# A change to a kernel

A Trainium2 kernel in raw Bass. Each change is traced through the code before it is run; then its result is given, and at the end why.

## The inputs

From the reference program:

~~~python
kernel_name = 'mk_macaron_d1_jaxref_r4_c60d41'
~~~

The reference program's inputs, by name, type and shape:

~~~text
L0_attn_x: float32 [16, 512, 256]
L0_attn_Wq: float32 [256, 256]
L0_attn_bq: float32 [256]
L0_attn_Wk: float32 [256, 256]
L0_attn_bk: float32 [256]
L0_attn_Wv: float32 [256, 256]
L0_attn_bv: float32 [256]
L0_attn_W0: float32 [256, 256]
L0_attn_b0: float32 [256]
L0_ffn_W_base: float32 [256, 256]
L0_ffn_b_base: float32 [256]
L0_ffn_W_enc: float32 [8, 256, 64]
L0_ffn_b_enc: float32 [8, 64]
L0_ffn_W_dec: float32 [8, 64, 256]
L0_ffn_b_dec: float32 [8, 256]
L0_ffn_W_down: float32 [8, 256, 64]
L0_ffn_b_down: float32 [8, 64]
L0_ffn_W_up: float32 [8, 64, 256]
L0_ffn_b_up: float32 [8, 256]
L0_ffn_connected_idx: int32 [8]
~~~

## The kernel

This version passes the check below. Parts that the changes do not touch are left out, as marked.

~~~python
from contextlib import ExitStack
import numpy as np
# ... lines 3 to 8 stand in the diff
ACT = mybir.ActivationFunctionType
AX = mybir.AxisListType
B, S, D = 16, 512, 256
H, HD = 16, 16
N, R = 8, 64
T = S // 128
C = D // 128
G = H // 4
NP = N // 2
# ... lines 18 to 23 left out
GT = D + 1 + R
CONST = dict(ident=128, half=N, less=N, cos=C * S, sin=C * S)
def constants():
    inv = (np.float32(1.0) / np.float32(10000.0) ** (np.arange(0, D, 2, dtype=np.float32) / np.float32(D)))
    ang = np.arange(S, dtype=np.float32)[:, None] * inv.astype(np.float32)[None, :]
    d = np.arange(D)
    cos = np.cos(ang)[:, d // 2].T.reshape(C, 128, S)
    sin = (np.sin(ang)[:, d // 2].T * np.where(d % 2, 1.0, -1.0)[:, None]).reshape(C, 128, S)
    n = np.arange(N)
    half = (np.arange(128)[:, None] // R == n[None, :] % 2)
    rows = [np.eye(128), half, np.tile(n - N, (128, 1)), *cos, *sin]
    return np.concatenate([r.astype(np.float32) for r in rows], axis=1)
class Batch:
    def __init__(self, number, odd):
        self.number, self.odd = number, odd % 2
    def __add__(self, d):
        return Batch(self.number + d, self.odd + d)
    def __sub__(self, d):
        return self + (-d)
def final(b):
# ... lines 44 to 49 stand in the diff
    def at(self, b, event):
        value = (b.number * self.per + event + 1) * self.unit
        return self.sem, max(value, 0) if isinstance(value, int) else value
QK = (("qk", 0, (15, 1)), ("ro1", 0, (16, 0)), ("ro2", 0, (17, 0)), ("ro3", 0, (18, 0)),
      ("ro1", 1, (17, 0)), ("ro2", 1, (18, 1)), ("ro3", 1, (19, 1)),
      ("qk", 2, (19, 0)), ("ro1", 2, (19, 1)), ("ro2", 2, (20, 1)), ("ro3", 2, (21, 1)),
      ("qk", 3, (20, 0)), ("ro1", 3, (20, 1)), ("ro2", 3, (22, 0)), ("ro3", 3, (23, 0)))
def schedule(do, i, now, old, new, load):
    p, n = i - 1, i + 1
    def step(name, *args):
        if name in do:
            do[name](*args)
    def dense(s, half):
        at = (s, half)
        if new and at == (16, 0): step("qk", n, 1)
        if now and half == 0 and s in (4, 8, 12, 16): step("mt", i, s // 4 - 1)
# ... lines 66 to 73 stand in the diff
            if at == (10, 0): step("zs", p, 1)
            for k, when in ((0, (13, 0)), (1, (14, 0)), (2, (16, 1)), (3, (17, 0))):
                if at == when:
                    step("gr", p, 1, k, 0)
                    step("gr", p, 1, k, 1)
            if at == (18, 0):
                step("cost", p, 1)
                step("pick", p, 1)
            if at == (21, 0): step("dn", p, 1)
        if new:
            if at == (0, 0): step("en", n, 0, 0)
            if at == (0, 1): step("en", n, 0, 1)
            if at == (1, 1): step("en", n, 0, 2)
            if at == (2, 0): step("en", n, 0, 3)
            if at == (2, 0): step("zs", n, 0)
            if at == (2, 1): step("gr", n, 0, 0, 0)
            if at == (3, 0): step("gr", n, 0, 0, 1)
            if at == (3, 1): step("gr", n, 0, 1, 0)
            if at == (4, 0):
                step("gr", n, 0, 1, 1)
# ... lines 94 to 101 stand in the diff
            if at == (11, 0): step("up", n, 0, 0)
            if at == (11, 1): step("st", n, 2, 0)
            if at == (12, 0): step("up", n, 0, 1)
            if at == (12, 1):
                step("st", n, 2, 1)
                step("rs", n, 2)
            if at == (13, 1):
                step("lx", n, 2, 0)
                step("lx", n, 2, 1)
            if at == (15, 0):
                step("tr", n, 2, 0)
                step("tr", n, 2, 1)
# ... lines 114 to 116 left out
        if old:
            if at == (1, 0): step("op", p, 1)
            if at == (1, 0): step("st", p, 1, 0)
            if at == (1, 1):
                step("st", p, 1, 1)
                step("rs", p, 1)
            if at == (3, 1): step("lx", p, 1, 0)
            if at == (4, 0): step("lx", p, 1, 1)
# ... lines 125 to 131 left out
        if old:
            if at == (22, 0): step("up", p, 1, 0)
            if at == (22, 1):
                step("up", p, 1, 1)
                step("store", p)
        if load:
            if at == (12, 1): step("load", i + 2)
            if at == (17, 0): step("st", i + 2, 0, 0)
            if at == (17, 1):
                step("st", i + 2, 0, 1)
                step("rs", i + 2, 0)
            if at == (18, 1):
                step("lx", i + 2, 0, 0)
                step("lx", i + 2, 0, 1)
        if at == (23, 0) and new:
            step("va", n, 0)
            step("va", n, 1)
        if at == (23, 1):
            if now: step("ot", i)
# ... lines 151 to 156 stand in the diff
                if 5 <= s < 21: step("s2", i, s - 5, half)
                if s < 16: step("s1", i, s, half)
                if s in (3, 7, 11, 15) and half: step("ms", i, s // 4)
                if 6 <= s < 22 and half == (s < 21): step("pv", i, s - 6)
            dense(s, half)
# ... lines 162 to 168 stand in the diff
    def one(i, number, odd):
        schedule(do, Batch(number, odd), now=0 <= i < B, old=1 <= i <= B, new=i + 1 < B, load=i + 2 < B)
    def known(i):
        one(i, i, i)
    for i in (-1, 0, 1):
        known(i)
    trips = (B - 4) // 2
# ... lines 176 to 178 left out
    for i in range(2 + 2 * trips, B + 1):
        known(i)
def macaron(nc, x_in, Wq, bq, Wk, bk, Wv, bv, W0, b0, W_base, b_base, W_enc, b_enc, W_dec, b_dec, W_down, b_down,
            W_up, b_up, connected_idx, const, out):
    with ExitStack() as ctx:
        def sb(name, shape, dt=F32):
            return ctx.enter_context(nc.sbuf_tensor(name, shape, dt))
        def sem(name):
# ... lines 187 to 194 stand in the diff
        bqk = sb("bqk", [128, 2, C])
        bd_t = sb("bd_t", [R, N])
        bd_sum = sb("bd_sum", [128, N])
        bdec = sb("bdec", [128, C, N])
        bv_bc, b0_bc = sb("bv_bc", [128, D]), sb("b0_bc", [128, D])
        be3 = sb("be3", [3, N * R], BF16)
        ones3 = sb("ones3", [3, 128], BF16)
        ones = sb("ones", [128, 128])
        cst = sb("cst", [128, sum(CONST.values())])
        ident_b = sb("ident_b", [128, 128], BF16)
        cidx = sb("cidx", [128, N])
        power = sb("power", [128, T, 1])
        ofs, v = 0, {}
        for name, width in CONST.items():
            v[name] = cst[:, ofs:ofs + width]
            ofs += width
        ident = v["ident"]
        xin = sb("xin", [128, T, D])
        x1 = [sb(f"x1_{o}", [128, T, D]) for o in range(2)]
# ... lines 214 to 222 stand in the diff
        loss = [sb(f"loss{f}", [128, N]) for f in range(2)]
        tiny = [sb(f"tiny{f}", [128, 4]) for f in range(2)]
# ... lines 225 to 234 stand in the diff
        stack = [[sb(f"stack{o}{a}", [KB + 2, H, S], BF16) for a in range(2)] for o in range(2)]
        va = sb("va", [128, T, H, 32])
        mx = sb("mx", [128, 2, 4 * T])
# ... lines 238 to 247 stand in the diff
        bank1, bank2, bank_o = ps[:, 0:2, :], ps[:, 2:4, :], ps[:, 4, :]
        late, early = ps[:, 5, :], [ps[:, 6, :], ps[:, 7, :]]
        def dense_bank(b, f, x):
            return late if f == 1 and not final(b) else early[x % 2]
        op_full = sig("op_full", 2)
        tr_full = [sig(f"tr_full{s}", C) for s in range(3)]
        en_full = [sig(f"en_full{f}", T) for f in range(2)]
        gr_full = [sig(f"gr_full{f}", NP) for f in range(2)]
# ... lines 256 to 260 left out
        mt_full = sig("mt_full", G)
        nt_full = sig("nt_full", T)
        ot_full = sig("ot_full", C)
        x_loaded = sig("x_loaded", 1, 16)
        stored = sig("stored", 1, 16)
        st_done = [sig(f"st_done{s}", T) for s in range(3)]
        mv_done = [sig(f"mv_done{s}", T) for s in range(3)]
# ... lines 268 to 273 stand in the diff
        z_step = [sig(f"z_step{f}", 5) for f in range(2)]
# ... lines 275 to 281 stand in the diff
        qb_done = sig("qb_done", 4)
        sh_done = sig("sh_done", 4)
        cos_done = sig("cos_done", 4)
        sin_done = sig("sin_done", 4)
        rope_done = sig("rope_done", 4)
        hi_done = sig("hi_done", 4)
        rest_done = sig("rest_done", 4)
        mi_done = sig("mi_done", 4)
        lo_done = sig("lo_done", 4)
# ... lines 291 to 303 left out
        rz_done = sig("rz_done", T)
        on_done = sig("on_done", T)
        oT_done = sig("oT_done", C)
        x2_done = sig("x2_done", 2)
        passed = sem("passed")
        s_first = sem("s_first")
        s_rest = sem("s_rest")
# ... lines 311 to 316 stand in the diff
        s_dec = sem("s_dec")
        s_ready = sem("s_ready")
        FIRST_LOADS, REST_LOADS = 8, 18
        block = ctx.enter_context(nc.Block())
        @block.sync
        def _(sp):
            x_view = x_in.rearrange("b (t p) d -> b p t d", p=128)
            o_view = out.rearrange("b (t p) d -> b p t d", p=128)
            def load(b):
                sp.wait_ge(*up_done[0].at(b - 1, 1))
                sp.dma_start(xin[:], x_view[b.number]).then_inc(x_loaded.sem, 16)
            def bring(signal, dst, src):
                sp.dma_start(dst, src).then_inc(signal, 16)
            enter(dict(load=load))
            with nc.allow_non_contiguous_dma(reason="small bias columns, once"):
                tables = CONST["ident"] + CONST["half"] + CONST["less"]
                bring(s_first, cst[:, 0:tables], const[:, 0:tables])
                bring(s_first, x1[0][0:1, 0:2, :],
                      b_enc.rearrange("(o a) r -> o a r", o=1).rearrange("o (a b) r -> o a (b r)", a=2))
# ... lines 336 to 342 stand in the diff
                for c in range(C):
                    bring(s_rest, wd_all[:, c], W_down[:, 128 * c:128 * c + 128, :].rearrange("n p r -> p n r"))
                    bring(s_rest, bqk[:, 0, c:c + 1], bq[128 * c:128 * c + 128].unsqueeze(1))
                    bring(s_rest, bqk[:, 1, c:c + 1], bk[128 * c:128 * c + 128].unsqueeze(1))
                bring(s_rest, wu_all[0:R], W_up.rearrange("n r d -> r n d"))
# ... lines 348 to 354 stand in the diff
                    bring(s_rest, w[:], a.rearrange("(c p) n -> p c n", p=128))
                bring(s_rest, bv_bc[:], bv.partition_broadcast(128))
                bring(s_rest, b0_bc[:], b0.partition_broadcast(128))
            def store(b):
                sp.wait_ge(*up_done[1].at(b, 1))
                sp.dma_start(o_view[b.number], x2[:]).then_inc(stored.sem, 16)
            def maxima(b, g):
# ... lines 362 to 365 left out
            def stack_up(b, k):
                sp.wait_ge(*lo_done.at(b, k))
# ... lines 368 to 370 left out
                for j, part in enumerate((Q_PARTS, K_PARTS)[k % 2]):
                    sp.dma_start(stack[b.odd][k % 2][HD * j:HD * j + HD, 8 * (k // 2):8 * (k // 2) + 8, :],
                                 scratch[b.odd][k][:, :, part, :].rearrange("h d n -> d h n")).then_inc(stacked[k].sem, 16)
            walk(sp, dict(load=load, store=store, mt=maxima, ro3=stack_up))
            sp.wait_ge(*stored.at(Batch(B - 1, 1), 0))
        @block.tensor
        def _(pe):
            def s1(b, hd, half):
# ... lines 379 to 393 left out
            def pv(b, n):
# ... lines 395 to 400 left out
                for a in range(4):
                    last = pe.matmul(bank_o[32 * a:32 * a + 32, :], va[:, t, 4 * g + a, :], pr[:, n % 2, a, :],
                                     start=(t == 0), stop=(t == T - 1))
                last.then_inc(pv_done.sem, 1)
            def maxima(b, g):
# ... lines 406 to 408 left out
                elif g == 1:
                    pe.wait_ge(*h_done[1].at(b - 1, 1))
                elif g == 2:
                    pe.wait_ge(*h_done[1].at(b - 1, T - 1))
                else:
                    pe.wait_ge(*r_done[1].at(b - 1, 1))
                pe.wait_ge(*mxl_done.at(b, g))
                pe.transpose(bank[0:32, 0:64].bitcast(BF16), mx2[:, g % 2, :, :].rearrange("p a b -> p (a b)"),
                             ident_b[:]).then_inc(mt_full.sem, 1)
            def transposed(b, s, c):
                bank = dense_bank(b, s, c)
                pe.wait_ge(*xn_done[s].at(b, T - 1))
                if s == 0:
                    pe.wait_ge(*va_done.at(b - 1, c))
# ... lines 423 to 428 stand in the diff
            def encode(b, f, t):
# ... lines 430 to 435 stand in the diff
                if f and t == 2 and not final(b):
# ... lines 437 to 444 stand in the diff
                late_f = f and not final(b)
                if part == 1:
                    pass
                elif p == 0:
                    pe.wait_ge(*h_done[f].at(b, T - 1))
                elif late_f or p >= 2:
                    pe.wait_ge(*r_done[f].at(b, p - (1 if late_f else 2)))
# ... lines 452 to 461 stand in the diff
                    last.then_inc(gr_full[f].sem, 1)
            def cost(b, f):
                bank = dense_bank(b, f, 0)
                pe.wait_ge(*z_step[f].at(b, 4))
                pe.wait_ge(*zm_done[f].at(b, 0))
                pe.matmul(bank[:, 0:N], ones[:], zt[f][:, 0, :], start=True, stop=False)
                pe.matmul(bank[:, 0:N], ones[:], z[f][:], start=False, stop=True).then_inc(cost_full[f].sem, 1)
            def down(b, f):
# ... lines 470 to 479 stand in the diff
                if half == 1:
                    pe.wait_ge(*(up_done[1].at(b, 0) if f and not final(b) else mid_done[f].at(b, 0)))
                elif f:
                    pe.wait_ge(*mid_done[1].at(b, 0))
# ... lines 484 to 493 stand in the diff
                if k == 0:
                    pe.wait_ge(*xT_done[2].at(b, C - 1))
                elif k >= 2:
# ... lines 497 to 503 stand in the diff
                pe.wait_ge(*qb_done.at(b, 2 + half))
# ... lines 505 to 511 stand in the diff
                bank = early[t % 2]
                if t >= 2:
                    pe.wait_ge(*on_done.at(b, t - 2))
                elif not final(b):
                    pe.wait_ge(*qb_done.at(b + 1, 2 + t))
                if t == 0:
                    pe.wait_ge(*raw_done.at(b, G - 1))
                for g in range(G):
                    last = pe.transpose(bank[:, 128 * g:128 * g + 128], raw[:, g, 128 * t:128 * t + 128], ident)
                last.then_inc(nt_full.sem, 1)
            def out_transposed(b):
                for c in range(C):
                    bank = early[c]
# ... lines 525 to 527 left out
                    for t in range(T):
                        last = pe.transpose(bank[:, 128 * t:128 * t + 128], on[:, t, 128 * c:128 * c + 128], ident)
                    last.then_inc(ot_full.sem, 1)
            def out_project(b, half):
                bank = late
                pe.wait_ge(*(x2_done.at(b, 0) if half else up_done[1].at(b - 1, 1)))
                if half == 0:
                    pe.wait_ge(*oT_done.at(b, C - 1))
                for t in range(2 * half, 2 * half + 2):
                    for c in range(C):
                        last = pe.matmul(bank[:, D * (t % 2):D * (t % 2) + D], oT[:, c, 128 * t:128 * t + 128],
                                         w_0[:, c, :], start=(c == 0), stop=(c == C - 1))
                last.then_inc(op_full.sem, 1)
# ... lines 541 to 547 stand in the diff
            last.then_inc(s_wt, 1)
            enter(do)
# ... lines 550 to 562 stand in the diff
            act.wait_ge(s_parts, 1)
            for n in range(3):
                act.dma_start(be3[n:n + 1, :], parts[0][0:1, n, :]).then_inc(s_row, 16)
            def s2(b, n, half):
                if half == 0:
                    act.wait_ge(*pv_done.at(b, n - 2))
                for a in range(2 * half, 2 * half + 2):
                    act.wait_ge(*s2_full.at(b, 4 * n + a))
                    act.activation(pr[:, n % 2, a, :], bank2[:, a % 2, :], ACT.Exp, scale=SCALE).then_inc(ex_done.sem, 1)
            def pv(b, n):
                g, t = divmod(n, T)
                if t == T - 1:
# ... lines 575 to 577 left out
                    act.copy(raw[:, g, :], bank_o).then_inc(raw_done.sem, 1)
            def maxima(b, g):
                bank = late
                act.wait_ge(*mt_full.at(b, g))
                act.wait_ge(*mq_done[g % 2].at(b, g // 2 - 1))
                act.copy(mT[:, g % 2, :], bank[0:32, 0:64].bitcast(BF16)).then_inc(mT_done.sem, 1)
            def transposed(b, s, c):
                if s < 2:
# ... lines 586 to 611 stand in the diff
                act.wait_ge(*lo_done.at(b, k - 2))
                if initial(b):
                    act.wait_ge(s_rest, 16 * REST_LOADS)
                act.activation(qb[k % 2][:], bank, ACT.Identity, bias=bqk[:, k % 2, k // 2:k // 2 + 1])\
                   .then_inc(qb_done.sem, 1)
            def high(b, k):
                act.wait_ge(*(put_done[k - 2].at(b, 0) if k >= 2 else put_done[k + 2].at(b - 1, 0)))
                act.wait_ge(*rope_done.at(b, k))
                act.copy(parts[k % 2][:, 0, :], qb[k % 2][:]).then_inc(hi_done.sem, 1)
            def middle(b, k):
                act.wait_ge(*rest_done.at(b, k))
                act.copy(parts[k % 2][:, 1, :], qb[k % 2][:]).then_inc(mi_done.sem, 1)
            def out_transposed(b):
                for c in range(C):
# ... lines 626 to 628 left out
                    act.copy(oT[:, c, :], early[c]).then_inc(oT_done.sem, 1)
            do = dict(s2=s2, pv=pv, mt=maxima, tr=transposed, en=encode, dn=down, qk=project,
                           ro2=high, ro3=middle, ot=out_transposed)
            enter(do)
            walk(act, do)
        @block.vector
        def _(dve):
            steps = [0]
            def link(ins):
                steps[0] += 1
                ins.then_inc(s_v, 1)
                dve.wait_ge(s_v, steps[0])
            def s1(b, hd, half):
# ... lines 642 to 645 left out
            def split_maxima(b, g):
# ... lines 647 to 650 left out
                dve.tensor_tensor(mx2[:, g % 2, 1, :], mx[:, g % 2, :], mx2[:, g % 2, 0, :], ALU.subtract)\
                   .then_inc(mxl_done.sem, 1)
            def statistics(b, s, half):
                src = (xin, x2, x1[b.odd])[s]
                dve.wait_ge(*(x_loaded.at(b, 0), x2_done.at(b, half), up_done[0].at(b, half))[s])
                for t in range(2 * half, 2 * half + 2):
                    dve.bn_stats(stats[s][:, t, :], src[:, t, :]).then_inc(st_done[s].sem, 1)
                for t in range(2 * half, 2 * half + 2):
                    dve.wait_ge(*st_done[s].at(b, t))
                    dve.sem_inc(passed, 1)
                    dve.bn_aggr(mv[s][:, t, :], stats[s][:, t, :]).then_inc(mv_done[s].sem, 1)
            def normalise(b, s, half):
                src = (xin, x2, x1[b.odd])[s]
                if half == 0:
                    if s == 2:
                        dve.wait_ge(*oT_done.at(b - 2, C - 1))
                    dve.wait_ge(*rs_done[s].at(b, 0))
# ... lines 668 to 673 stand in the diff
                if p == 0:
                    dve.wait_ge(*zm_done[f].at(b - 1, 0))
                bank = dense_bank(b, f, p)
                dve.wait_ge(*gr_full[f].at(b, p))
                dve.tensor_tensor_reduce(bank[:, 0:GT], bank[:, 0:GT], gram_w[:, p, :], 1.0, 0.0, ALU.mult, ALU.add,
                                         r[f][:, p:p + 1]).then_inc(r_done[f].sem, 1)
                if p == NP - 1:
                    dve.wait_ge(*r_done[f].at(b, NP - 1))
                    dve.tensor_tensor(z[f][:].rearrange("p (a e) -> p a e", e=2), r[f][:].unsqueeze(2).to_broadcast([128, NP, 2]),
                                      v["half"].rearrange("p (a e) -> p a e", e=2), ALU.mult).then_inc(zm_done[f].sem, 1)
            def cost(b, f):
                bank = dense_bank(b, f, 0)
                dve.wait_ge(*cost_full[f].at(b, 0))
                dve.tensor_copy(loss[f][:], bank[:, 0:N]).then_inc(loss_done[f].sem, 1)
            def choose(b, f):
                step, t = pick[f], tiny[f]
# ... lines 690 to 703 left out
            def up(b, f, half):
                bank = dense_bank(b, f, half)
# ... lines 706 to 708 left out
                dve.scalar_tensor_tensor(out=dst[:, q, :], in0=bank.rearrange("p (t d) -> p t d", d=D), scalar=0.5,
                                         in1=src[:, q, :], op0=ALU.mult, op1=ALU.add).then_inc(up_done[f].sem, 1)
            def values(b, half):
                if half == 0:
                    dve.wait_ge(*pv_done.at(b - 1, G * T - 1))
                bank = early[half]
                dve.wait_ge(*va_full.at(b, half))
                dve.tensor_tensor(va[:, 2 * half:2 * half + 2, :, 0:HD], bank.rearrange("p (t h d) -> p t h d", t=2, d=HD),
                                  bv_bc[:].rearrange("p (h d) -> p h d", d=HD).unsqueeze(1).to_broadcast([128, 2, H, HD]),
                                  ALU.add).then_inc(va_done.sem, 1)
            def swap(b, k):
                dve.wait_ge(*qb_done.at(b, k))
                dve.sem_inc(passed, 1)
                dve.stream_shuffle(qs[k % 2][:], qb[k % 2][:], [e ^ 1 for e in range(32)]).then_inc(sh_done.sem, 1)
                dve.wait_ge(*sh_done.at(b, k))
                dve.tensor_tensor(qs[k % 2][:], qs[k % 2][:], v["sin"][:, S * (k // 2):S * (k // 2) + S], ALU.mult).then_inc(sin_done.sem, 1)
            def low(b, k):
                dve.wait_ge(*mi_done.at(b, k))
                dve.tensor_tensor(parts[k % 2][:, 2, :], qb[k % 2][:], parts[k % 2][:, 1, :], ALU.subtract)\
                   .then_inc(lo_done.sem, 1)
            def natural(b, t):
# ... lines 730 to 732 left out
                rows = early[t % 2].rearrange("p (h e) -> p h e", e=32)
# ... lines 734 to 736 left out
                                  rz[:, t % 2, :].unsqueeze(2).to_broadcast([128, H, HD]), ALU.mult).then_inc(on_done.sem, 1)
            def out_project(b, half):
                if half == 0:
                    dve.wait_ge(*stored.at(b - 1, 0))
                    dve.wait_ge(*b0_done.at(b, 0))
                bank = late
                dve.wait_ge(*op_full.at(b, half))
# ... lines 744 to 750 stand in the diff
            link(dve.memset(ones[:], 1.0))
            link(dve.memset(ones3[:], 1.0))
# ... lines 753 to 759 stand in the diff
            link(dve.tensor_copy(parts[0][0:1, 1, :], be_rest))
# ... lines 761 to 774 stand in the diff
            link(dve.tensor_scalar(cidx[:], z[0][:], 0.0, float(N - 1), ALU.max, ALU.min))
            link(dve.tensor_scalar(gram_w[:, :, 0:D], w_dec, -2.0, None, ALU.mult))
            dve.wait_ge(s_wt, 2)
            for p in range(NP):
                for e in range(2):
                    q = slice(R * e, R * e + R)
                    dve.tensor_scalar(gram_w[q, p, D:D + 1], ps[q, 3, 10 * p + e:10 * p + e + 1], -1.0, None, ALU.mult)
                    dve.tensor_copy(gram_w[q, p, D + 1:GT], ps[q, 2, 128 * p + R * e:128 * p + R * e + R])
# ... lines 783 to 788 stand in the diff
        @block.gpsimd
        def _(pool):
            def deviations(b, s):
                pool.wait_ge(*mv_done[s].at(b, T - 1))
                pool.sem_inc(passed, 1)
                pool.tensor_scalar(rs[s][:], mv[s][:, :, 1:2], EPS, None, ALU.add).then_inc(eps_done[s].sem, 1)
                pool.wait_ge(*eps_done[s].at(b, 0))
                pool.tensor_tensor(rs[s][:], rs[s][:], power[:], ALU.pow).then_inc(rs_done[s].sem, 1)
            def bias_x1(b):
                pool.wait_ge(*xn_done[2].at(b, T - 1))
                x = x1[b.odd]
                pool.tensor_tensor(x[:], x[:], b0_bc[:].unsqueeze(1).to_broadcast([128, T, D]), ALU.add)\
                    .then_inc(b0_done.sem, 1)
            def rotate(b, k):
                q = qb[k % 2]
                pool.wait_ge(*sh_done.at(b, k))
                pool.tensor_tensor(q[:], q[:], v["cos"][:, S * (k // 2):S * (k // 2) + S], ALU.mult).then_inc(cos_done.sem, 1)
                pool.wait_ge(*cos_done.at(b, k))
                pool.wait_ge(*sin_done.at(b, k))
                pool.tensor_tensor(q[:], q[:], qs[k % 2][:], ALU.add).then_inc(rope_done.sem, 1)
            def rest(b, k):
                q = qb[k % 2]
                pool.wait_ge(*hi_done.at(b, k))
                pool.tensor_tensor(q[:], q[:], parts[k % 2][:, 0, :], ALU.subtract).then_inc(rest_done.sem, 1)
            def offsets(b, f):
                zs = z_step[f]
                pool.wait_ge(*loss_done[f].at(b - 1, 0))
                pool.wait_ge(*xT_done[f].at(b, C - 1))
                for c in range(C):
                    pool.sem_inc(passed, 1)
                    pool.tensor_scalar(zt[f][:, c, :], bdec[:, c, :], sx[f][:, c:c + 1], None, ALU.mult).then_inc(zs.sem, 1)
# ... lines 820 to 822 left out
                pool.tensor_tensor(zt[f][:, 0, :], zt[f][:, 0, :], bd_sum[:], ALU.add).then_inc(zs.sem, 1)
                pool.wait_ge(*zs.at(b, 3))
                pool.sem_inc(passed, 1)
                pool.tensor_scalar(zt[f][:, 0, :], zt[f][:, 0, :], sxx[f][:, 0:1], sxx[f][:, 1:2], ALU.add, ALU.add)\
                    .then_inc(zs.sem, 1)
            def choose(b, f):
                if initial(b):
# ... lines 830 to 852 stand in the diff
        "L0_attn_b0", "L0_ffn_W_base", "L0_ffn_b_base", "L0_ffn_W_enc", "L0_ffn_b_enc", "L0_ffn_W_dec", "L0_ffn_b_dec",
        "L0_ffn_W_down", "L0_ffn_b_down", "L0_ffn_W_up", "L0_ffn_b_up", "L0_ffn_connected_idx"]
def kernel(**inputs):
    import concourse.bacc as bacc
    from concourse.bass_utils import run_bass_kernel_spmd
    nc = bacc.Bacc("TRN2", target_bir_lowering=False, num_devices=1, dynamic_dma_scratch_size=1024)
    arrays, args = {}, []
# ... lines 860 to 863 left out
    args.append(nc.dram_tensor("out_0_dram", (B, S, D), F32, kind="ExternalOutput").ap())
# ... lines 865 to 867 left out
~~~

## The check

Each version is built for the chip and then run in the instruction-level simulator with its race detector on. The run must end, and the outputs must be finite and agree with the reference within bounds. A version can fail by a data race, a semaphore race, a deadlock, NaN or inf, wrong values, a read of memory that it has not written, or a refusal by the build. The simulator fills memory that was never written with NaN and refuses most reads of bytes that still belong to an earlier tile.

## Change 1, to the kernel above

~~~diff
--- before.py
+++ after.py
@@ -3,6 +3,7 @@
 import concourse.bass as bass
 from concourse import mybir
 F32 = mybir.dt.float32
+FR = mybir.dt.float32r
 BF16 = mybir.dt.bfloat16
 I32 = mybir.dt.int32
 ALU = mybir.AluOpType
@@ -44,6 +45,8 @@
     return isinstance(b.number, int) and b.number == B - 1
 def initial(b):
     return isinstance(b.number, int) and b.number == 0
+def at_most_last(b):
+    return Batch(B - 1, B - 1) if isinstance(b.number, int) and b.number > B - 1 else b
 class Signal:
     def __init__(self, sem, per, unit=1):
         self.sem, self.per, self.unit = sem, per, unit
@@ -66,8 +69,10 @@
         if old:
             if at == (0, 0): step("op", p, 0)
             if at == (5, 0): step("tr", p, 1, 0)
+            if at == (5, 1): step("tl", p, 1, 0)
             if at == (5, 1): step("tr", p, 1, 1)
-            if at == (6, 0): step("en", p, 1, 0)
+            if at == (6, 0): step("tl", p, 1, 1)
+            if at == (6, 1): step("en", p, 1, 0)
             if at == (7, 0): step("en", p, 1, 1)
             if at == (8, 1): step("en", p, 1, 2)
             if at == (9, 0): step("en", p, 1, 3)
@@ -94,8 +99,8 @@
                 step("gr", n, 0, 2, 0)
             if at == (4, 1): step("gr", n, 0, 2, 1)
             if at == (5, 0): step("gr", n, 0, 3, 0)
-            if at == (5, 1): step("gr", n, 0, 3, 1)
-            if at == (6, 1):
+            if at == (6, 0): step("gr", n, 0, 3, 1)
+            if at == (7, 0):
                 step("cost", n, 0)
                 step("pick", n, 0)
             if at == (10, 0): step("dn", n, 0)
@@ -151,6 +156,8 @@
             if load:
                 step("tr", i + 2, 0, 0)
                 step("tr", i + 2, 0, 1)
+                step("tl", i + 2, 0, 0)
+                step("tl", i + 2, 0, 1)
     for s in range(24):
         for half in (0, 1):
             if now:
@@ -162,7 +169,7 @@
 def enter(do):
     first = Batch(0, 0)
     for name, args in (("load", ()), ("st", (0, 0)), ("st", (0, 1)), ("rs", (0,)), ("lx", (0, 0)), ("lx", (0, 1)),
-                       ("tr", (0, 0)), ("tr", (0, 1))):
+                       ("tr", (0, 0)), ("tr", (0, 1)), ("tl", (0, 0)), ("tl", (0, 1))):
         if name in do:
             do[name](first, *args)
 def walk(engine, do):
@@ -187,8 +194,9 @@
             return ctx.enter_context(nc.semaphore(name))
         def sig(name, per, unit=1):
             return Signal(sem(name), per, unit)
-        w_q, w_k, w_v, w_0, w_b = (sb(n, [128, C, D]) for n in ("w_q", "w_k", "w_v", "w_0", "w_b"))
-        w_e = sb("w_e", [128, C, N, R])
+        w_q, w_k, w_v, w_0 = (sb(n, [128, C, D]) for n in ("w_q", "w_k", "w_v", "w_0"))
+        w_eh, w_el = (sb(n, [128, C, N, R], FR) for n in ("w_eh", "w_el"))
+        w_bh, w_bl = (sb(n, [128, C, D], FR) for n in ("w_bh", "w_bl"))
         wd_all = sb("wd_all", [128, C, N, R])
         wu_all = sb("wu_all", [R + 1, N, D])
         gram_w = sb("gram_w", [128, NP, GT])
@@ -214,9 +222,10 @@
         x2 = sb("x2", [128, T, D])
         xn = [sb(f"xn{s}", [128, T, D + 1 if s < 2 else D]) for s in range(2)]
         xn.append(sb("xn2", [128, T, D]))
-        xT = [sb(f"xT{s}", [128, C, S]) for s in range(3)]
+        xh, xl = ([sb(f"{n}{f}", [128, C, S], FR) for f in range(2)] for n in ("xh", "xl"))
+        xT = sb("xT", [128, C, S])
         stats, mv, rs = ([sb(f"{n}{s}", [128, T, w]) for s in range(3)] for n, w in (("st", 6), ("mv", 2), ("rs", 1)))
-        h = [sb(f"h{f}", [128, T, N * R]) for f in range(2)]
+        h = sb("h", [128, T, N * R])
         sx, sxx = ([sb(f"{n}{f}", [128, C]) for f in range(2)] for n in ("sx", "sxx"))
         r = [sb(f"r{f}", [128, NP]) for f in range(2)]
         z = [sb(f"z{f}", [128, N]) for f in range(2)]
@@ -225,10 +234,10 @@
         key = [sb(f"key{f}", [128, 2, N]) for f in range(2)]
         adapter = [sb(f"adapter{f}", [128, 1], I32) for f in range(2)]
         zt = [sb(f"zt{f}", [128, C, N]) for f in range(2)]
-        wd = [sb(f"wd{f}", [128, C, R]) for f in range(2)]
-        wu = [sb(f"wu{f}", [R + 1, D]) for f in range(2)]
+        wdh, wdl = (sb(n, [128, C, R], FR) for n in ("wdh", "wdl"))
+        wu = sb("wu", [R + 1, D])
         bdn = [sb(f"bdn{f}", [R, 1]) for f in range(2)]
-        mid = [sb(f"mid{f}", [R + 1, S]) for f in range(2)]
+        mid = sb("mid", [R + 1, S])
         qb = [sb(f"qb{k}", [128, S]) for k in range(2)]
         qs = [sb(f"qs{k}", [128, S]) for k in range(2)]
         parts = [sb(f"parts{k}", [128, 3, S], BF16) for k in range(2)]
@@ -238,10 +247,12 @@
         mx2 = sb("mx2", [128, 2, 2, 4 * T], BF16)
         mT = sb("mT", [2 * 4 * T, 2, 128], BF16)
         pr = sb("pr", [128, 2, 4, S])
+        w_e = pr[:, 0, 0:2, :].rearrange("p c (n r) -> p c n r", r=R)
+        w_b = pr[:, 0, 2, :].rearrange("p (c d) -> p c d", d=D)
         raw = sb("raw", [128, G, S])
         rz = sb("rz", [128, 2, H])
         on = xn[2]
-        oT = xT[2]
+        oT = xT
         scratch = [[nc.dram_tensor(f"scratch{o}{k}", [8, HD, 3, S], BF16, kind="Internal").ap() for k in range(4)]
                    for o in range(2)]
         ps = ctx.enter_context(nc.psum_tensor("ps", [128, 8, 512], F32))
@@ -268,6 +279,8 @@
         rs_done = [sig(f"rs_done{s}", 1) for s in range(3)]
         eps_done = [sig(f"eps_done{s}", 1) for s in range(3)]
         xn_done = [sig(f"xn_done{s}", T) for s in range(3)]
+        xh_done = [sig(f"xh_done{s}", C) for s in range(2)]
+        xl_done = [sig(f"xl_done{s}", C) for s in range(2)]
         xT_done = [sig(f"xT_done{s}", C) for s in range(3)]
         h_done = [sig(f"h_done{f}", T) for f in range(2)]
         r_done = [sig(f"r_done{f}", NP) for f in range(2)]
@@ -275,7 +288,7 @@
         zm_done = [sig(f"zm_done{f}", 1) for f in range(2)]
         loss_done = [sig(f"loss_done{f}", 1) for f in range(2)]
         pick = [sig(f"pick{f}", 6) for f in range(2)]
-        sel = [sig(f"sel{f}", 3) for f in range(2)]
+        sel = [sig(f"sel{f}", 4) for f in range(2)]
         mid_done = [sig(f"mid_done{f}", 1) for f in range(2)]
         up_done = [sig(f"up_done{f}", 2) for f in range(2)]
         b0_done = sig("b0_done", 1)
@@ -311,6 +324,7 @@
         s_const = sem("s_const")
         s_fill = sem("s_fill")
         s_row = sem("s_row")
+        s_split = sem("s_split")
         s_wt = sem("s_wt")
         s_v = sem("s_v")
         s_parts = sem("s_parts")
@@ -336,7 +350,7 @@
                 bring(s_first, cidx[:].bitcast(I32), connected_idx.partition_broadcast(128))
                 for c in range(C):
                     bring(s_first, bdec[:, c], b_dec[:, 128 * c:128 * c + 128].rearrange("n p -> p n"))
-                bring(s_first, h[1][:, 0:2, :].rearrange("p a (b c) -> p (a b) c", c=D),
+                bring(s_first, raw[:, 0:2, :].rearrange("p a (b c) -> p (a b) c", c=D),
                       W_dec.rearrange("(a b) r d -> (b r) a d", b=2))
                 for c in range(C):
                     bring(s_first, w_e[:, c], W_enc[:, 128 * c:128 * c + 128, :].rearrange("n p r -> p n r"))
@@ -348,7 +362,8 @@
                 bring(s_rest, wu_all[R:R + 1], b_up.unsqueeze(0))
                 bring(s_rest, x2[R:R + 1, 0, :], b_base.unsqueeze(0))
                 bring(s_rest, bd_t[:], b_down.rearrange("n r -> r n"))
-                for w, a in ((w_b, W_base), (w_q, Wq), (w_k, Wk)):
+                bring(s_rest, w_b, W_base.rearrange("(c p) n -> p c n", p=128))
+                for w, a in ((w_q, Wq), (w_k, Wk)):
                     bring(s_rest, w[:], a.rearrange("(c p) n -> p c n", p=128))
                 bring(s_rest, cst[:, tables:], const[:, tables:])
                 for w, a in ((w_v, Wv), (w_0, W0)):
@@ -423,6 +438,7 @@
                     pe.wait_ge(*oT_done.at(b - 2, c))
                 if s == 1 and c > 0 and not final(b):
                     pe.wait_ge(*xT_done[1].at(b, c - 1))
+                    pe.wait_ge(*xl_done[1].at(b, c - 1))
                 for t in range(T):
                     last = pe.transpose(bank[:, 128 * t:128 * t + 128], xn[s][:, t, 128 * c:128 * c + 128], ident)
                 last.then_inc(tr_full[s].sem, 1)
@@ -430,6 +446,7 @@
                 bank = dense_bank(b, f, t)
                 late_f = f and not final(b)
                 if t == 0:
+                    pe.wait_ge(*xl_done[f].at(b, C - 1))
                     pe.wait_ge(*xT_done[f].at(b, C - 1))
                 elif late_f or t >= 2:
                     pe.wait_ge(*h_done[f].at(b, t - (1 if late_f else 2)))
@@ -437,8 +454,9 @@
                     pe.wait_ge(*mT_done.at(b + 1, 1))
                 pe.matmul(bank, ones3[:], be3[:], start=True, stop=False)
                 for c in range(C):
-                    last = pe.matmul(bank, xT[f][:, c, 128 * t:128 * t + 128], w_e[:, c].rearrange("p n r -> p (n r)"),
-                                     start=False, stop=(c == C - 1))
+                    for x, w in ((xh, w_eh), (xh, w_el), (xl, w_eh)):
+                        last = pe.matmul(bank, x[f][:, c, 128 * t:128 * t + 128], w[:, c].rearrange("p n r -> p (n r)"),
+                                         start=False, stop=(c == C - 1 and x is xl))
                 last.then_inc(en_full[f].sem, 1)
             def gram(b, f, p, part):
                 bank = dense_bank(b, f, p)
@@ -452,10 +470,10 @@
                 if f and p == 2 and part == 0 and not final(b):
                     pe.wait_ge(*mT_done.at(b + 1, 3))
                 for t in range(2 * part, 2 * part + 2):
-                    pe.matmul(bank[:, 0:D + 1], h[f][:, t, 128 * p:128 * p + 128], xn[f][:, t, :],
+                    pe.matmul(bank[:, 0:D + 1], h[:, t, 128 * p:128 * p + 128], xn[f][:, t, :],
                               start=(t == 0), stop=(t == T - 1), skip_group_check=True)
                     for e in range(2):
-                        hh = h[f][:, t, 128 * p + R * e:128 * p + R * e + R]
+                        hh = h[:, t, 128 * p + R * e:128 * p + R * e + R]
                         last = pe.matmul(bank[R * e:R * e + R, D + 1:GT], hh, hh, start=False, stop=(t == T - 1),
                                          skip_group_check=True)
                 if part == 1:
@@ -470,10 +488,13 @@
                 bank = dense_bank(b, f, 1)
                 if initial(b):
                     pe.wait_ge(s_rest, 16 * REST_LOADS)
-                    pe.wait_ge(s_fill, 5)
-                pe.wait_ge(*sel[f].at(b, 2))
-                for c in range(C):
-                    last = pe.matmul(bank[0:R, :], wd[f][:, c, :], xT[f][:, c, :], start=(c == 0), stop=(c == C - 1))
+                    pe.wait_ge(s_fill, 4)
+                    pe.wait_ge(s_split, 2)
+                pe.wait_ge(*sel[f].at(b, 3))
+                for c in range(C):
+                    for w, x in ((wdh, xh), (wdl, xh), (wdh, xl)):
+                        last = pe.matmul(bank[0:R, :], w[:, c, :], x[f][:, c, :], start=(c == 0 and w is wdh and x is xh),
+                                         stop=(c == C - 1 and x is xl))
                 last.then_inc(dn_full[f].sem, 1)
             def up(b, f, half):
                 bank = dense_bank(b, f, half)
@@ -484,10 +505,11 @@
                 for t in range(2 * half, 2 * half + 2):
                     o = bank[:, D * (t % 2):D * (t % 2) + D]
                     for c in range(C):
-                        pe.matmul(o, xT[f][:, c, 128 * t:128 * t + 128], w_b[:, c, :], start=(c == 0), stop=False)
+                        for n, (x, w) in enumerate(((xh, w_bh), (xh, w_bl), (xl, w_bh))):
+                            pe.matmul(o, x[f][:, c, 128 * t:128 * t + 128], w[:, c, :], start=(c == 0 and n == 0), stop=False)
                     if t == 0 and f == 0:
                         pe.wait_ge(*mid_done[f].at(b, 0))
-                    last = pe.matmul(o, mid[f][:, 128 * t:128 * t + 128], wu[f][:], start=False, stop=True)
+                    last = pe.matmul(o, mid[:, 128 * t:128 * t + 128], wu[:], start=False, stop=True)
                 last.then_inc(up_full[f].sem, 1)
             def project(b, k):
                 bank = early[k % 2]
@@ -497,7 +519,7 @@
                     pe.wait_ge(*qb_done.at(b, k - 2))
                 w, m = (w_q, w_k)[k % 2], k // 2
                 for c in range(C):
-                    last = pe.matmul(bank, w[:, c, 128 * m:128 * m + 128], xT[2][:, c, :], start=(c == 0), stop=(c == C - 1))
+                    last = pe.matmul(bank, w[:, c, 128 * m:128 * m + 128], xT[:, c, :], start=(c == 0), stop=(c == C - 1))
                 last.then_inc(qk_full.sem, 1)
             def values(b, half):
                 bank = early[half]
@@ -505,7 +527,7 @@
                 pe.wait_ge(*on_done.at(b - 1, 2 + half))
                 for t in range(2 * half, 2 * half + 2):
                     for c in range(C):
-                        last = pe.matmul(bank[:, D * (t % 2):D * (t % 2) + D], xT[2][:, c, 128 * t:128 * t + 128],
+                        last = pe.matmul(bank[:, D * (t % 2):D * (t % 2) + D], xT[:, c, 128 * t:128 * t + 128],
                                          w_v[:, c, :], start=(c == 0), stop=(c == C - 1))
                 last.then_inc(va_full.sem, 1)
             def natural(b, t):
@@ -541,7 +563,7 @@
             do = dict(s1=s1, s2=s2, pv=pv, mt=maxima, tr=transposed, en=encode, gr=gram, cost=cost, dn=down,
                           up=up, qk=project, va=values, nt=natural, ot=out_transposed, op=out_project)
             pe.wait_ge(s_first, 16 * FIRST_LOADS)
-            w_dec = h[1][:, 0:2, :].rearrange("p a (b c) -> p (a b) c", c=D)
+            w_dec = raw[:, 0:2, :].rearrange("p a (b c) -> p (a b) c", c=D)
             for p in range(NP):
                 for c in range(C):
                     last = pe.transpose(ps[:, c, 128 * p:128 * p + 128], w_dec[:, p, 128 * c:128 * c + 128], ident)
@@ -550,13 +572,14 @@
             pe.wait_ge(s_dec, 1)
             for p in range(NP):
                 for c in range(C):
-                    w = h[1][:, 2 + c, 128 * p:128 * p + 128]
+                    w = raw[:, 2 + c, 128 * p:128 * p + 128]
                     pe.matmul(ps[:, 2, 128 * p:128 * p + 128], w, w, start=(c == 0), stop=(c == C - 1))
                 for c in range(C):
-                    w = h[1][:, 2 + c, 128 * p:128 * p + 128]
+                    w = raw[:, 2 + c, 128 * p:128 * p + 128]
                     last = pe.matmul(ps[:, 3, 8 * p:8 * p + N], w, bdec[:, c, :], start=(c == 0), stop=(c == C - 1))
             last.then_inc(s_wt, 1)
             pe.wait_ge(s_row, 48)
+            pe.wait_ge(s_split, 1)
             walk(pe, do)
         @block.scalar
         def _(act):
@@ -586,26 +609,34 @@
                     if c == 0:
                         act.wait_ge(*z_step[s].at(b - 1, 4))
                         act.wait_ge(*up_done[s].at(b - 1, 1))
+                        if s == 0:
+                            act.wait_ge(*r_done[0].at(b - 1, NP - 1))
+                            act.wait_ge(*r_done[1].at(b - 3, NP - 1))
+                        else:
+                            act.wait_ge(*lo_done.at(at_most_last(b + 1), 3))
                     bank = dense_bank(b, s, c)
+                    spare = (h[:, 0, :], h[:, 1, :]) if s == 0 else (qb[0][:], qb[1][:])
                     act.wait_ge(*tr_full[s].at(b, c))
-                    act.activation(xT[s][:, c, :], bank, ACT.Identity, accum_out=sx[s][:, c:c + 1])
-                    act.activation(bank, bank, ACT.Square, accum_out=sxx[s][:, c:c + 1]).then_inc(xT_done[s].sem, 1)
+                    act.copy(xh[s][:, c, :], bank).then_inc(xh_done[s].sem, 1)
+                    act.activation(spare[0], bank, ACT.Square, accum_out=sxx[s][:, c:c + 1])
+                    act.activation(spare[1], bank, ACT.Identity, accum_out=sx[s][:, c:c + 1]).then_inc(xT_done[s].sem, 1)
                 else:
                     if c == 0:
                         act.wait_ge(*x2_done.at(b - 2, 1))
                     act.wait_ge(*tr_full[s].at(b, c))
-                    act.copy(xT[s][:, c, :], early[c]).then_inc(xT_done[s].sem, 1)
+                    act.copy(xT[:, c, :], early[c]).then_inc(xT_done[s].sem, 1)
             def encode(b, f, t):
-                if t == 0:
-                    act.wait_ge(*r_done[f].at(b - 1, NP - 1))
+                if t == 0 and f == 1:
+                    act.wait_ge(*r_done[1].at(b - 1, NP - 1))
+                    act.wait_ge(*r_done[0].at(at_most_last(b + 2), NP - 1))
                 bank = dense_bank(b, f, t)
                 act.wait_ge(*en_full[f].at(b, t))
-                act.activation(h[f][:, t, :], bank, ACT.Relu).then_inc(h_done[f].sem, 1)
+                act.activation(h[:, t, :], bank, ACT.Relu).then_inc(h_done[f].sem, 1)
             def down(b, f):
                 bank = dense_bank(b, f, 1)
                 act.wait_ge(*dn_full[f].at(b, 0))
                 act.wait_ge(*sel[f].at(b, 1))
-                act.activation(mid[f][0:R, :], bank[0:R, :], ACT.Relu, bias=bdn[f][:, 0:1]).then_inc(mid_done[f].sem, 1)
+                act.activation(mid[0:R, :], bank[0:R, :], ACT.Relu, bias=bdn[f][:, 0:1]).then_inc(mid_done[f].sem, 1)
             def project(b, k):
                 bank = early[k % 2]
                 act.wait_ge(*qk_full.at(b, k))
@@ -668,6 +699,10 @@
                 for t in range(2 * half, 2 * half + 2):
                     dve.tensor_scalar(xn[s][:, t, 0:D], src[:, t, :], mv[s][:, t, 0:1], rs[s][:, t, :],
                                       ALU.subtract, ALU.mult).then_inc(xn_done[s].sem, 1)
+            def low_part(b, s, c):
+                bank = dense_bank(b, s, c)
+                dve.wait_ge(*xh_done[s].at(b, c))
+                dve.tensor_tensor(xl[s][:, c, :], bank, xh[s][:, c, :].bitcast(F32), ALU.subtract).then_inc(xl_done[s].sem, 1)
             def gram(b, f, p, part):
                 if part == 0:
                     return
@@ -744,7 +779,7 @@
                 q = slice(2 * half, 2 * half + 2)
                 dve.tensor_tensor(x2[:, q, :], bank.rearrange("p (t d) -> p t d", d=D), x1[b.odd][:, q, :], ALU.add)\
                    .then_inc(x2_done.sem, 1)
-            do = dict(s1=s1, ms=split_maxima, st=statistics, lx=normalise, gr=gram, cost=cost, pick=choose, up=up, va=values,
+            do = dict(s1=s1, ms=split_maxima, st=statistics, lx=normalise, tl=low_part, gr=gram, cost=cost, pick=choose, up=up, va=values,
                            ro1=swap, ro3=low, nt=natural,
                            op=out_project)
             dve.memset(power[:], -0.5).then_inc(s_const, 1)
@@ -753,7 +788,7 @@
             for o in range(2):
                 link(dve.memset(xn[o][:, :, D:D + 1], 1.0))
             dve.wait_ge(s_first, 16 * FIRST_LOADS)
-            w_dec = h[1][:, 0:2, :].rearrange("p a (b c) -> p (a b) c", c=D)
+            w_dec = raw[:, 0:2, :].rearrange("p a (b c) -> p (a b) c", c=D)
             be, be_rest = (x1[o][0:1, 0:2, :].rearrange("p a b -> p (a b)") for o in range(2))
             link(dve.tensor_copy(parts[0][0:1, 0, :], be))
             link(dve.tensor_tensor(be_rest, be, parts[0][0:1, 0, :], ALU.subtract))
@@ -761,14 +796,16 @@
             dve.tensor_tensor(parts[0][0:1, 2, :], be_rest, parts[0][0:1, 1, :], ALU.subtract).then_inc(s_parts, 1)
             link(dve.tensor_copy(ident_b[:], ident))
             enter(do)
+            link(dve.tensor_copy(w_eh[:], w_e))
+            dve.tensor_tensor(w_el[:], w_e, w_eh[:].bitcast(F32), ALU.subtract).then_inc(s_split, 1)
             link(dve.tensor_scalar(bdec[:], bdec[:], -2.0, None, ALU.mult))
             sq = key[0]
             link(dve.tensor_tensor(sq[:], bdec[:], bdec[:], ALU.mult))
             link(dve.tensor_tensor(bd_sum[:], sq[:, 0, :], sq[:, 1, :], ALU.add))
             link(dve.tensor_scalar(bd_sum[:], bd_sum[:], S / 4.0, None, ALU.mult))
             dve.wait_ge(s_wt, 1)
-            link(dve.tensor_copy(h[1][:, 2, :], ps[:, 0, :]))
-            dve.tensor_copy(h[1][:, 3, :], ps[:, 1, :]).then_inc(s_dec, 1)
+            link(dve.tensor_copy(raw[:, 2, :], ps[:, 0, :]))
+            dve.tensor_copy(raw[:, 3, :], ps[:, 1, :]).then_inc(s_dec, 1)
             link(dve.tensor_copy(z[0][:], cidx[:].bitcast(I32)))
             link(dve.tensor_scalar(z[1][:], z[0][:], 0.0, float(N), ALU.is_lt, ALU.mult))
             link(dve.tensor_tensor(z[0][:], z[0][:], z[1][:], ALU.add))
@@ -783,6 +820,8 @@
             link(dve.tensor_copy(power[:], power[:]))
             dve.tensor_copy(power[:], power[:]).then_inc(s_ready, 1)
             dve.wait_ge(s_rest, 16 * REST_LOADS)
+            link(dve.tensor_copy(w_bh[:], w_b))
+            dve.tensor_tensor(w_bl[:], w_b, w_bh[:].bitcast(F32), ALU.subtract).then_inc(s_split, 1)
             dve.tensor_tensor(wu_all[R:R + 1], wu_all[R:R + 1],
                               x2[R:R + 1, 0:1, :].to_broadcast([1, N, D]), ALU.add).then_inc(s_ready, 1)
             walk(dve, do)
@@ -830,23 +869,26 @@
                     pool.wait_ge(s_ready, 2)
                 pool.wait_ge(*pick[f].at(b, 5))
                 pool.wait_ge(*up_done[f].at(b - 1, 1))
+                pool.wait_ge(*(up_done[0].at(at_most_last(b + 2), 1) if f else up_done[1].at(b - 3, 1)))
                 pool.sem_inc(passed, 1)
                 n = pool.value_load(adapter[f][0:1, 0:1], min_val=0, max_val=N - 1)
-                pool.tensor_copy(wd[f][:], wd_all[:, :, bass.ds(n, 1), :].rearrange("p c o r -> p c (o r)"))\
-                    .then_inc(sel[f].sem, 1)
+                w = wd_all[:, :, bass.ds(n, 1), :].rearrange("p c o r -> p c (o r)")
+                pool.tensor_copy(wdh[:], w).then_inc(sel[f].sem, 1)
                 pool.tensor_copy(bdn[f][:], bd_t[:, bass.ds(n, 1)]).then_inc(sel[f].sem, 1)
-                pool.tensor_copy(wu[f][:], wu_all[:, bass.ds(n, 1), :].rearrange("p o d -> p (o d)")).then_inc(sel[f].sem, 1)
+                pool.wait_ge(*sel[f].at(b, 0))
+                pool.tensor_tensor(wdl[:], w, wdh[:].bitcast(F32), ALU.subtract).then_inc(sel[f].sem, 1)
+                pool.tensor_copy(wu[:], wu_all[:, bass.ds(n, 1), :].rearrange("p o d -> p (o d)")).then_inc(sel[f].sem, 1)
             do = dict(rs=deviations, b0=bias_x1, ro1=rotate, ro2=rest, zs=offsets, pick=choose)
             pool.wait_ge(s_const, 1)
             enter(do)
             pool.wait_ge(*rs_done[0].at(Batch(0, 0), 0))
+            pool.memset(mid[R:R + 1, :], 1.0).then_inc(s_fill, 1)
+            pool.wait_ge(s_fill, 1)
             for o in range(2):
-                pool.memset(mid[o][R:R + 1, :], 1.0).then_inc(s_fill, 1)
-                pool.wait_ge(s_fill, 2 * o + 1)
                 pool.memset(stack[o][1][KB:KB + 2, :, :], -1.0).then_inc(s_fill, 1)
-                pool.wait_ge(s_fill, 2 * o + 2)
+                pool.wait_ge(s_fill, o + 2)
             pool.memset(va[:, :, :, HD:2 * HD], 1.0).then_inc(s_fill, 1)
-            pool.wait_ge(s_fill, 5)
+            pool.wait_ge(s_fill, 4)
             pool.wait_ge(s_ready, 1)
             walk(pool, do)
 _INS = ["L0_attn_x", "L0_attn_Wq", "L0_attn_bq", "L0_attn_Wk", "L0_attn_bk", "L0_attn_Wv", "L0_attn_bv", "L0_attn_W0",
~~~

### Trace

1. The diff in order.
 - FR dtype and `at_most_last` are added.
 - Schedule: `tl` steps are added, `en` p,1,0 moves to (6,1), `gr` n,0,3,1 to (6,0), and cost/pick to (7,0).
 - Weights: `w_e`, `w_b` become hi/lo FR pairs. The fp32 originals become views of `pr[:, 0]`.
 - `xT[0]`, `xT[1]` become `xh`, `xl`. `h`, `mid` and `wu` are shared by both f, and `wd` becomes `wdh`/`wdl`, also shared.
 - Semaphores: `xh_done`, `xl_done` and `s_split` are added, `sel` has 4 events, and `s_fill` ends at 4.
 - W_dec staging moves from `h[1]` to `raw`.
 - Matmuls become three-term. ACT squares into a spare. DVE gains `low_part` and the weight splits, and Pool gains `wdl`.

2. Space. The growth is near the limit, so it is added in bytes.
 - Weights to `gram_w`: 8192+8192+4096+4096+8192+5136 = 37904. Through `power`: 50960.
 - `xin`, `x1`, `x2`, `xn`: 79664. `xh`/`xl` 16384 and `xT` 4096: 100144. Statistics 432 and `h` 8192: 108768.
 - Small tensors, `wdh`/`wdl`, `wu`, `mid`: 113360. `qb`, `qs`, `parts`: 127696. `stack` 65536: 193232.
 - `va` through `mT`: 202192. `pr` 16384, `raw` 8192, `rz` 128: 226896.
 - Active size is 229376, less the 1024 of `dynamic_dma_scratch_size=1024`, which gives 228352. Rounding the small tensors to 32 bytes costs a few hundred bytes. It fits.

3. Do the `pr` views survive until they are split? `w_e` comes with `s_first`: tables, b_enc, cidx, 2 bdec, W_dec, 2 w_e = 8 = FIRST_LOADS. `w_b` is among 6+4+3+1+2+2 = 18 = REST_LOADS.
 - DVE waits for each before its split.
 - The first ACT write to `pr` is `s2` of batch 0 in trip 0. It needs `s2_full` from PE, which has passed `pe.wait_ge(s_split, 1)` before its walk and `pe.wait_ge(s_split, 2)` in batch 0's `down` in trip -1. Closed.
 - Shapes: 512 = 8*64 and 512 = 2*256 match.

4. Does the startup deadlock? DVE's `enter` now ends with `tl`, waiting for `xh_done`. ACT's copy needs `tr_full`. PE runs `enter(do)` before `pe.wait_ge(s_dec, 1)`, and its transposes need `xn_done`, produced by `lx` earlier in DVE's list. ACT's new waits for batch 0 are `r_done[0].at(-1, 3)` = 0 and `r_done[1].at(-3, 3)`, clamped to 0. `s_parts` comes before DVE's `enter`. No cycle. `raw` is written by its normal user only in trip 0, after the setup matmuls.

5. Shared `h`. In trip i, f=0 belongs to n=i+1, f=1 to p=i-1, and the spare writes to i+2.
 - Spare, b=i+2: `r_done[0].at(b - 1, NP - 1)` is batch i+1 and `r_done[1].at(b - 3, NP - 1)` is i-1. Those are exactly the last grams of the trip.
 - `encode` f=0 follows on ACT in the next trip, with no f=1 gram between. PE waits for `xT_done` before encoding, so the spare results are complete.
 - `encode` f=1, b=i-1: `r_done[0].at(at_most_last(b + 2), NP - 1)` is i+1. `gr` n,0,3,1 is at (6,0), the encode at (6,1), so progress holds. At i=15 and 16 the clamp gives batch 15, already done. In a middle trip i=6, it is batch 7. Closed.

6. Spare for s=1 is `qb`. In trip i with b=i-1 ACT waits for `lo_done.at(at_most_last(b + 1), 3)`, batch i, whose ro3 k=3 ran in trip i-1 at (23,0). Batch i+1 starts its qk at (15,1), later than (5,1). Both `qb` buffers are idle. At i=16 the clamp gives 15. Closed.
 - Square for c=0 and c=1 both write `spare[0]` with no wait between. Both are on ACT, whose queue the Trainium skill's PSUM page calls strict FIFO, and nobody reads the values.

7. Transposed banks. For non-final f=1 both c use `late`. PE for c=1 waits for `xT_done[1]` and `xl_done[1]` of c-1. `tl` c=0 is listed at (5,1) before `tr` c=1, so DVE can supply it. `encode` t=0 waits for both signals at C-1. For s=0, c uses early[0] and early[1], next used by that encode. The final batch does the same.
 - At (6,0) DVE takes `tl` p,1,1 before `gr` n,0,3,1, and its `tr` came at (5,1). No inversion.

8. ACT against DVE on one bank: after `xh_done`, DVE's `low_part` reads the bank while ACT's Square and Identity may still read it. The old in-place Square would have been a write racing this read, but it now goes to SBUF. What remains is read beside read. The Trainium skill's PSUM page says such simultaneous reads in one bank and quadrant raise a collision on the chip. Bytes are not altered by either side, so a detector based on a write does not object; one following banks would. This remains open.

9. `xh`/`xl` lifetime. ACT waits for `up_done[s].at(b - 1, 1)` before overwriting `xh`. DVE follows `xh_done`, so `xl` is covered too. `sx` and `sxx` are guarded by `z_step` as before, and `xT_done` rides on the last activation.

10. Shared `wdh`, `wdl`, `wu`, `mid`. Pool f=0, b=i+1, waits for `up_done[1].at(b - 3, 1)`, batch i-2, finished in the previous trip at (22,1). Pool f=1, b=i-1, waits for `up_done[0]` of batch i+1, done at (12,0) before pick at (18,0). ACT writes `mid` after `sel[f].at(b, 1)`, which follows those waits.
 - The `sel` values for b=0 are wdh 1, bdn 2, wdl 3, wu 4. Pool waits for 1 before `wdl` reads `wdh`. PE waits for `at(b, 3)` = 4. Two increments before a wait for the first occur in order, as in `st_done`.
 - `s_fill`: mid 1, stack 2 and 3, va 4, and PE waits for 4. The mid ones row is written once, and ACT writes only rows 0:R.

11. Arithmetic and legality. Terms hh, h·lo and lo·h drop only lo·lo. Each group starts once: encode by the bias matmul, down by `c == 0 and w is wdh and x is xh`, up by `c == 0 and n == 0`. Every FR operand is written under an FR name by ACT, DVE or Pool. Pool touches only SBUF. The fp32 and bf16 matmuls in the same groups are separate instructions.

12. The capacity, lifetime and count suspicions close. The riskiest access is `low_part` reading the bank beside ACT. The changed destination `spare[0]` removes the write, and `xl_done` protects against PE's reuse. A read-read bank objection is the remaining risk. The forecast is a pass.

Verdict before the run: it passes the check (chance of passing: 73 in 100).

### Result

The version failed with a data race.

~~~text
PsumBankConflict: PSUM bank conflict (core 0): DVE READ(ps) and the earlier Activation READ(ps) both use PSUM bank 6, partitions 0-31, and nothing orders them: the earlier instruction is Activation instruction #6 and engine DVE is only synchronized with Activation instructions through #4.
Prior Instruction I-5222 : ACT Activation out=[dt.float32@h_set+512:[[2048, 128], [1, 512]], dt.float32@sx0_set:[[2, 128], [1, 1]]] in=[dt.float32@ps_set+3072:[[4096, 128], [1, 512]], 0, 1, 0] func=ActivationFunctionType.Identity  update:S[xT_done0]++1
Current Instruction I-7245 : DVE TensorTensor wait:S[xh_done0]>=1 out=[dt.float32r@xl0_set:[[1024, 128], [1, 512]]] in=[dt.float32@ps_set+3072:[[4096, 128], [1, 512]], dt.float32@xh0_set:[[1024, 128], [1, 512]]] op=AluOpType.subtract  update:S[xl_done0]++1
~~~

## Trying a fix

Step 8 found it: DVE's `low_part` subtract reads bank 6 after `xh_done0` reaches 1, synchronized with Activation through #4, while Identity #6 also reads it. The repair must order DVE after `xT_done`, and the same line serves both values of `s` and `c`.

~~~diff
--- before.py
+++ after.py
@@ -703,4 +703,5 @@
                 bank = dense_bank(b, s, c)
                 dve.wait_ge(*xh_done[s].at(b, c))
+                dve.wait_ge(*xT_done[s].at(b, c))
                 dve.tensor_tensor(xl[s][:, c, :], bank, xh[s][:, c, :].bitcast(F32), ALU.subtract).then_inc(xl_done[s].sem, 1)
             def gram(b, f, p, part):
~~~

`xT_done` rides on the Identity, the last ACT read of the bank, and ACT needs nothing from the `low_part` of the same `c` to reach it, so no cycle forms. PE already waits for `xl_done` before reuse. Later increments follow the counted ones on ACT. No space changes. The remaining risk is a second fault hidden behind this early stop: the repeated writes to `spare`, the shared buffers, or the numerical effect of the split. A pass is more likely than not. Chance of passing: 75 in 100.

The patched version failed with a data race.

~~~text
RaceCondition: Single-core race (core 0)
WRITE(h) without proper synchronization with prior op WRITE(h) which is Activation instruction #5, but this WRITE is only synchronized with Activation instructions through #0.
Prior Instruction I-5221 : ACT Activation out=[dt.float32@h_set:[[2048, 128], [1, 512]], dt.float32@sxx0_set:[[2, 128], [1, 1]]] in=[dt.float32@ps_set+3072:[[4096, 128], [1, 512]], 0, 1, 0] func=ActivationFunctionType.Square 
Current Instruction I-5225 : ACT Activation out=[dt.float32@h_set:[[2048, 128], [1, 512]], dt.float32@sxx0_set+1:[[2, 128], [1, 1]]] in=[dt.float32@ps_set+3584:[[4096, 128], [1, 512]], 0, 1, 0] func=ActivationFunctionType.Square 
~~~

### A second try, on top of the first

The run shows that the bank fault on `ps` is gone and that another one, likely hidden by its earlier stop, now shows. Both writes to `h` in the message are ACT Squares into `spare[0]`, which is `h[:, 0, :]` for `s == 0`. The prior one is Activation #5, reading the bank at offset 3072 with `c` 0; the current one reads offset 3584 with `c` 1 and is synchronized only through #0. Step 6 leaned on queue order, but nothing waits for completion. Change 1 set this off by giving both values of `c` one spare; `spare[1]` and the `qb` pair for `s == 1` repeat the slip. A repair can complete the Identity of `c - 1` before the next pair, so ACT waits for its own `xT_done`, which covers all four buffers without more space.

~~~diff
--- before.py
+++ after.py
@@ -617,4 +617,6 @@
                     bank = dense_bank(b, s, c)
                     spare = (h[:, 0, :], h[:, 1, :]) if s == 0 else (qb[0][:], qb[1][:])
+                    if c > 0:
+                        act.wait_ge(*xT_done[s].at(b, c - 1))
                     act.wait_ge(*tr_full[s].at(b, c))
                     act.copy(xh[s][:, c, :], bank).then_inc(xh_done[s].sem, 1)
~~~

The wait counts the Identity of `c - 1`, and that Square precedes it on ACT, so both spares are complete before reuse. The awaited increment comes from an earlier ACT instruction, so no cycle forms, and later increments follow the wait. Across batches, `z_step`, `up_done`, `r_done` and `lo_done` guard the first writes, and PE's wait for `xT_done` covers the reuse by `encode` and `project`. No space changes. A further hidden fault in the shared buffers or the split's precision remains possible. Chance of passing: 77 in 100.

The patched version passed the check.

The run confirms that the two added waits order both reported pairs; it was not run on a chip. The patch cures both faults. It gives up the overlap of `low_part` with ACT's Square and Identity, and, where the two `c` use the `early` banks, of the `c == 1` activations with those of `c == 0`. The second try overstated two points. The run before it could have stopped before DVE's read of the bank, so it did not by itself show that the bank fault was gone; the passing run does. The `qb` pair repeats the slip only in the final batch: in every other batch PE waits for `xT_done[1]` of `c - 1` before the transpose of `c == 1`, and ACT waits for that transpose through `tr_full`. Waiting for `xT_done` makes the kept `xh_done` wait redundant, since the copy comes earlier on ACT. The same waits serve `s == 1`, though no run tested that branch's hunk alone.

## Why change 1 failed

The rule for the bank is in the Trainium skill's PSUM page: two engines may not access one bank and quadrant at once, reads against reads included. Before the change DVE had no `low_part`, and PE reused the bank only after ACT's last access.

The second rule is that, outside the PE's matmuls and transposes, the check wants two writes to the same bytes ordered by completion, even when one engine issues both. Queue order and unread values do not excuse them. Before the change Identity wrote `xT[s][:, c, :]`, separate for each `c`, and Square wrote back into its bank; for both `c` in `late`, PE waited for `xT_done` between them.

A chip would be harmed by the bank fault. The skill page measured ScalarE read with VectorE read as a `PSUM_COLLISION`, status 1004, with mostly wrong data for colliding readers. DVE starts on the copy's increment, so overlap is likely (not run). The two Squares leave values that nobody reads, so harm there is not shown.

The trace in hindsight. Step 8 reached the right lines and weighed them wrongly. It cited the skill page's collision rule, then wrote "Bytes are not altered by either side, so a detector based on a write does not object" and left the point open. The page says that colliding readers mostly get wrong values. It also named a detector that follows banks, and the forecast counted on the other kind without a ground for it.

Step 6 likewise saw that both Squares write `spare[0]` "with no wait between" and excused them by strict FIFO and by the values being unread. Starting in order is not completion, and the second run reports that pair. The kernel's own `link` helper, which waits on DVE for DVE's own increment, was a printed hint that one engine's order is not taken as enough.

Step 9 saw that `xT_done` rides on the last activation but asked only about buffer lifetime. Both waits in the patched version use that signal. Step 12 named the `low_part` access as the riskiest, set the Square's SBUF destination and `xl_done` against it, and still forecast a pass. The first does not stop reads, and the second guards only against PE. The space, load-count and `sel` numbers of steps 2, 3 and 10 hold on recount.

To carry over. When a change lets a second engine access a PSUM bank and quadrant that another engine uses, check that every access by the first engine there, reads included, comes before the increment that the second waits for or after the second has finished. Instructions that follow the increment on the first engine are not covered by it. When a change makes one engine other than the PE write the same scratch bytes twice, look for a wait on completion, direct or through another engine, or an explicit drain between the writes, even if nobody reads them.
